# A change to a kernel

A Trainium2 kernel in raw Bass. Each change is traced through the code before it is run; then its result is given, and at the end why.

## The inputs

From the reference program:

~~~python
kernel_name = 'mk_hybrid_d1_jaxref_r4_0cc6c8'
~~~

The reference program's inputs, by name, type and shape:

~~~text
L0_attn_a_hidden_states: float32 [4, 1024, 512]
L0_attn_a_Wq: float32 [512, 512]
L0_attn_a_Wk: float32 [512, 512]
L0_attn_a_Wv: float32 [512, 512]
L0_attn_a_Wo: float32 [512, 512]
L0_attn_a_gamma: float32 [32]
L0_attn_a_beta: float32 [32]
L0_attn_b_Wqkv_w: float32 [576, 512]
L0_attn_b_Wqkv_b: float32 [576]
L0_attn_b_out_w: float32 [512, 512]
L0_attn_b_out_b: float32 [512]
L0_ffn_W_gate: float32 [16, 512]
L0_ffn_W_qkv: float32 [1536, 512]
~~~

## The kernel

This version passes the check below. Parts that the changes do not touch are left out, as marked.

~~~python
from contextlib import ExitStack
import concourse.bass as bass
from concourse import mybir
F32 = mybir.dt.float32
F32R = mybir.dt.float32r
BF16 = mybir.dt.bfloat16
ALU = mybir.AluOpType
ACT = mybir.ActivationFunctionType
AX_X = mybir.AxisListType.X
P = 128
B, T, C = 4, 1024, 512
HEADS, D = 16, 32
HG = P // D
NG = HEADS // HG
KC = C // P
NT = T // P
CHUNK = 512
NC = T // CHUNK
TPC = CHUNK // P
# ... lines 20 to 22 left out
DMA = 16
SLOTS = 5
# ... lines 25 to 33 stand in the diff
    (0, "A", [(0, 0, 512, 0)]),
    (0, "A", [(1, 128, 384, 0)]),
# ... lines 36 to 44 left out
NKB = len(KEY_BURSTS)
FULL = [n for n, burst in enumerate(KEY_BURSTS) if burst[1] == "B"]
ROW_BURSTS = [
# ... lines 48 to 55 left out
    [(7, 0, 4, 0)],
    [(7, 1, 4, 0)],
# ... lines 58 to 68 stand in the diff
    return max(P * (kb - TPC * c) - q0, 0)
def parts_of(part):
    bursts = [n for n, burst in enumerate(KEY_BURSTS) if burst[1] == part]
# ... lines 72 to 74 left out
        for kb, q0, width, col in KEY_BURSTS[n][2]:
# ... lines 76 to 80 left out
def norm_events(s):
    events = [("load", s, t) for t in range(TILES)] + [("stats", s, t) for t in range(TILES - 1)]
    for t in range(NT):
        if t + TILES - 1 < NT:
            events.append(("stats", s, t + TILES - 1))
        events.append(("ln", s, t))
        if t + TILES < NT:
# ... lines 88 to 110 stand in the diff
def weight(event, kinds):
    if event[0] == "more":
        return weight(event[1], kinds)
# ... lines 114 to 121 stand in the diff
        return [(("rs", ph, c), 3)]
    if kind == "mqa":
        return [(("rs", ph, c), 3), (("rw", ph, c), 6)]
    return [(("nrm", ph, c), 2)]
def phase(kinds, ph):
    s = ph // NG
    at = [[] for _ in range(HALVES)]
# ... lines 129 to 133 left out
    if kinds[s] != "squared":
        at[3].insert(0, ("mxt", ph, 1))
    if more:
# ... lines 137 to 157 stand in the diff
    queue = [(e, since, until) for part, since, until in work for e in in_halves(part, kinds)]
    events, carry = [], 0.0
# ... lines 160 to 162 left out
        for e, _, until in queue:
# ... lines 164 to 172 left out
def two_banks(events):
    placed, ended, since = [], set(), {}
    def end(e):
        since.pop(e, None)
        ended.add(e)
        placed.append(e)
        for other in since:
            since[other] += 1
    for e in events:
        starts = e[0] == "more" or e[0] in UNITS and e not in since and e not in ended
        while starts and since and (len(since) == 2 or since[next(iter(since))]):
            end(next(iter(since)))
        if e[0] == "more":
            since[e[1]] = 0
            placed.append(e)
        elif e[0] not in UNITS:
            placed.append(e)
        elif e not in ended:
            end(e)
    return placed
# ... lines 193 to 202 stand in the diff
                events.append(("mxr", 0, 0))
            if n == 6:
# ... lines 205 to 211 stand in the diff
        outs = []
        if s:
            outs = [("rload", s - 1, t) for t in range(TILES)]
# ... lines 215 to 237 stand in the diff
    events += [("av", last, "C"), ("sm", last, "C")] + [e for e, _ in sums_done(kinds[-1], last, 1)]
# ... lines 239 to 245 stand in the diff
    def next(self):
        self.n += 1
        return self.n
class Signals:
    def __init__(self, nc, ctx):
        self.all = []
        def sem(name):
            self.all.append(ctx.enter_context(nc.semaphore(name)))
            return self.all[-1]
        self.loaded = sem("loaded")
        self.built = sem("built")
        self.cleared = sem("cleared")
# ... lines 258 to 263 left out
        self.normed = sem("normed")
        self.work_ready = [sem(f"work_ready{n}") for n in range(2)]
        self.work_free = [sem(f"work_free{n}") for n in range(2)]
        self.keys_scored = sem("keys_scored")
# ... lines 268 to 274 stand in the diff
        self.max_split = sem("max_split")
        self.logits_ready = sem("logits_ready")
        self.gate_exp = sem("gate_exp")
        self.picked = sem("picked")
# ... lines 279 to 282 left out
        self.key_squares = sem("key_squares")
        self.query_squares = sem("query_squares")
# ... lines 285 to 291 left out
def make_constants(nc, ctx, sg):
    def sb(name, shape, dt=F32):
# ... lines 294 to 299 stand in the diff
        "ones16": sb("ones16", [P, P], BF16),
        "head_mean": sb("head_mean", [P, HG, D]),
        "head_eps": sb("head_eps", [P, HG, D]),
# ... lines 303 to 307 left out
    with nc.Block() as block:
        @block.gpsimd
        def _(pool):
# ... lines 311 to 326 left out
            pool.affine_select(out=k["head_mean"][:], in_=k["head_mean"][:], compare_op=ALU.is_ge, fill=0.0, base=0,
                               pattern=[[-D, HG], [0, D]], channel_multiplier=1).then_inc(sg.built, 1)
            pool.wait_ge(sg.built, 7)
# ... lines 330 to 335 stand in the diff
    nc.all_engine_barrier(sems_to_clear=sg.range)
    return k
def load_rows(w):
    return w.rearrange("(kc p) n -> p kc n", p=P)
def prepare_squared(nc, sg, k, psum, w, dram):
    with ExitStack() as ctx:
        def sb(name, shape, dt=F32):
            return ctx.enter_context(nc.sbuf_tensor(name, shape, dt))
# ... lines 344 to 362 left out
            dve.tensor_copy(w["feature_bias"][:], psum[:, 0, 0:1])
# ... lines 364 to 408 left out
def act_buffers(nc, ctx, soft):
    tag = "soft" if soft else "squared"
    def sb(name, shape, dt=F32):
        return ctx.enter_context(nc.sbuf_tensor(f"{name}_{tag}", shape, dt))
    m = {
        "tiles": sb("tiles", [P, TILES, C]),
        "rest": sb("rest", [P, TILES, C]),
        "stats": sb("stats", [P, NT, 6]),
        "mean_var": sb("mean_var", [P, NT, 2]),
        "var_eps": sb("var_eps", [P, NT]),
# ... lines 419 to 438 stand in the diff
        for name in ("logit_max", "exp_sum", "top", "best"):
            m[name] = sb(name, [P, NT])
        m["picking"] = sb("picking", [P, 2, C])
        m["k_token"] = sb("k_token", [P, NT, HG, D])
        m["inverse"] = sb("inverse", [P, 2, NT, HEADS])
        m["few_inverse"] = sb("few_inverse", [P, TPC, HG])
# ... lines 445 to 454 stand in the diff
def act_program(nc, sg, k, psum, m, weights, stages, source, result):
    kinds = [kind for kind, _ in stages]
    soft = kinds[0] != "squared"
    events = plan(kinds)
# ... lines 459 to 463 left out
    bursts = [e for e in events if e[0] in ("keys", "rows")]
    burst_number = {e: n for n, e in enumerate(bursts)}
    of_kind = {}
    for e in bursts:
        of_kind[e] = sum(o[0] == e[0] for o in of_kind)
    order = {name: [e for e in events if e[0] == name] for name in
             ("load", "rload", "stats", "out", "mxr", "krep", "vst", "ksq", "qsq", "kvar", "vscale", "nrm", "rs", "rw", "gate")}
    order["split"] = [e for e in events if e[0] in ("q", "q2", "k2", "ks", "kt")]
# ... lines 472 to 477 stand in the diff
    def w_of(s):
        return weights[kinds[s]]
    def bank(e):
        return unit[e] % 2
    def wait_work(eng, e):
        eng.wait_ge(sg.work_ready[bank(e)], unit[e] // 2 + 1)
    def wait_free(eng, e):
        eng.wait_ge(sg.work_free[bank(e)], unit[e] // 2 + 1)
    def score_bank(e, i):
        return 2 + 2 * ((2 * burst_number[e] + i // 2) % 3) + i % 2
    def score_pair(e, a):
        first = score_bank(e, 2 * a)
# ... lines 490 to 494 left out
    def wait_slot(eng, ph, n):
        before = NKB * ph + n - SLOTS
        if before >= 0:
            old, burst = divmod(before, NKB)
            part = KEY_BURSTS[burst][1]
            if soft and part == "B":
                wait_work(eng, ("av", old, part))
                eng.wait_ge(sg.probs_added, additions(old, burst))
            else:
                wait_work(eng, ("sm", old, part))
    def y_of(ph):
# ... lines 506 to 524 stand in the diff
        return (NT * s + t) // TILES + 1
    def tile_of(tensor, t):
        return tensor[:, P * t:P * t + P]
# ... lines 528 to 532 left out
        return sum(kind_of(stage_of(o)) in kind for o in order[name][:place[e]])
    def stage_of(e):
        return e[1] // NG if e[0] in ("rs", "rw") else e[1]
    with nc.Block() as block:
        @block.sync
        def _(sp):
            for e in events:
                u = e[0]
                if u == "load":
                    _, s, t = e
                    at = tile_slot(s, t)
                    if tile_uses(s, t) > 1:
                        wait_work(sp, ("ln", *divmod(NT * s + t - TILES, NT)))
# ... lines 546 to 551 stand in the diff
                    if tile_uses(s, t) > 1:
                        sp.wait_ge(sg.stored[at], DMA * (tile_uses(s, t) - 1))
                    sp.dma_start(m["rest"][:, at, :], rows_of(source, s, t)).then_inc(sg.rest_in[at], DMA)
                elif u == "out":
                    _, s, t = e
                    at = tile_slot(s, t)
# ... lines 558 to 565 left out
        def _(pool):
            steps = Count()
            def then(ins):
                ins.then_inc(sg.pool_step, 1)
                pool.wait_ge(sg.pool_step, steps.next())
            def square(out, x):
                then(pool.tensor_tensor(out, x[:, HIGH].bitcast(F32), x[:, LOW].bitcast(F32), ALU.add))
# ... lines 573 to 579 stand in the diff
                if u == "stats":
                    _, s, t = e
                    pool.wait_ge(sg.variance, place[e] + 1)
# ... lines 583 to 586 left out
                elif u == "keys":
                    _, ph, n = e
                    c, part, parts = KEY_BURSTS[n]
                    if part != "B":
                        pool.wait_ge(sg.probs_ready, 2 * (of_kind[e] + 1))
                        for kb, q0, _, col in parts:
                            first = col + behind(c, kb, q0)
# ... lines 594 to 597 left out
                    elif soft and n > FULL[0]:
# ... lines 599 to 604 left out
                        pool.tensor_tensor(m["full_sum"][:], before, slot(ph, n)[:], ALU.add).then_inc(sg.probs_added, 1)
                elif u == "mxr":
                    _, ph, c = e
                    pool.wait_ge(sg.row_max, place[e] + 1)
# ... lines 609 to 621 stand in the diff
                    some = slice(TPC * c, TPC * c + TPC)
                    pool.tensor_copy(m["k_token"][:, some, 1:HG, :],
                                     m["k_token"][:, some, 0:1, :].broadcast_to([P, TPC, HG - 1, D])).then_inc(sg.replicated, 1)
# ... lines 625 to 630 left out
                elif u == "ksq":
                    _, ph, c = e
# ... lines 633 to 645 stand in the diff
                    pool.wait_ge(sg.key_weights, NC * (ph + 1))
                    for n in range(NT // 2):
                        wait_free(pool, ("v2", s, g // 2, n))
                    values = m["v"][:, v_of(ph), :, P * (g % 2):P * (g % 2) + P].rearrange("p t (i d) -> p t i d", d=D)
# ... lines 650 to 653 left out
                    x = m["rest"][:, tile_slot(s, t), :]
# ... lines 655 to 662 left out
                    x = m["rest"][:, tile_slot(s, t), :]
                    pool.wait_ge(sg.rest_in[tile_slot(s, t)], DMA * tile_uses(s, t))
                    pool.tensor_tensor(x, x, weights["mqa"]["bo"][:], ALU.add).then_inc(sg.biased, 1)
        @block.scalar
        def _(act):
            def take_out(e, out, source, bias=None):
                wait_work(act, e)
                if bias is None:
                    ins = act.activation(out, source, ACT.Copy)
                else:
                    ins = act.activation(out, source, ACT.Identity, bias=bias)
                ins.then_inc(sg.work_free[bank(e)], 1)
            for e in events:
                u = e[0]
                if u == "keys":
                    _, ph, n = e
                    c, part, parts = KEY_BURSTS[n]
                    width = sum(p[2] for p in parts)
                    wait_slot(act, ph, n)
                    for a in range(2):
                        act.wait_ge(sg.keys_scored, 2 * of_kind[e] + a + 1)
                        act.activation(slot(ph, n)[:, 2 * a:2 * a + 2, 0:width], score_pair(e, a)[:, :, 0:width],
                                       ACT.Exp if soft else ACT.Square, scale=SCALE).then_inc(sg.probs_ready, 1)
                elif u == "ln":
                    _, s, t = e
                    if s and t == 0:
# ... lines 689 to 700 stand in the diff
                    take_out(e, m["v_parts"][:, e[2]], work[:, bank(e), :])
                elif u == "gate_exp":
                    act.wait_ge(sg.logits_ready, sum(o[1] < e[1] for o in order["gate"]) + 1)
# ... lines 704 to 710 stand in the diff
                    if ph >= Y_RING and part == "A":
                        wait_work(act, ("out", (ph - Y_RING) // NG, NT - 1))
                    take_out(e, y_of(ph)[:, CHUNK * c:CHUNK * c + CHUNK], work[:, bank(e), :])
                elif u == "sm" and e[2] != "C":
                    _, ph, part = e
# ... lines 716 to 723 left out
        def _(dve):
            steps = Count()
# ... lines 726 to 731 stand in the diff
                t, n = e[2], place[e]
                if n >= 2:
# ... lines 734 to 741 left out
            for e in events:
# ... lines 743 to 757 left out
                    dve.tensor_reduce(m["minus_max"][:, c].rearrange("p t i -> p i t"),
                                      m["maxima"][:, ph % 2, :, TPC * c:TPC * c + TPC, 0:c + 1],
                                      AX_X, ALU.max, negate=True).then_inc(sg.row_max, 1)
                elif u == "stats":
# ... lines 762 to 768 left out
                    dve.tensor_scalar(m["minus_mean"][:, t:t + 1], m["mean_var"][:, t, 0:1], -1.0, None, ALU.mult)
# ... lines 770 to 782 stand in the diff
                    wait_work(dve, e)
# ... lines 784 to 823 left out
                    dve.tensor_tensor(out, out, weights["mqa"]["bv"][:, None, :].broadcast_to([P, TPC, D]), ALU.add)\
# ... lines 825 to 877 left out
                elif u == "out":
                    _, s, t = e
                    wait_work(dve, e)
                    x = m["rest"][:, tile_slot(s, t), :]
# ... lines 882 to 890 left out
                    else:
                        if kind_of(s) == "mqa":
                            dve.wait_ge(sg.biased, earlier("out", e, "mqa") + 1)
                        else:
                            dve.wait_ge(sg.rest_in[tile_slot(s, t)], DMA * tile_uses(s, t))
                        dve.tensor_tensor(x, work[:, bank(e), :], x, ALU.add).then_inc(sg.work_free[bank(e)], 1)
        @block.tensor
# ... lines 898 to 903 stand in the diff
                    begun.add(e)
                    return terms[:len(terms) // 2]
                return terms[len(terms) // 2:] if e in begun else terms
            def free(e):
                if unit[e] >= 2 and e not in begun:
                    pe.wait_ge(sg.work_free[bank(e)], unit[e] // 2)
                return work[:, bank(e), :]
            def ready(e, ins):
                if not opening:
                    ins.then_inc(sg.work_ready[bank(e)], 1)
            def need(e):
# ... lines 915 to 925 stand in the diff
                    ins = pe.matmul(out, wt[:, kc, cols], m["xnT"][:, kc, CHUNK * c:CHUNK * c + CHUNK],
# ... lines 927 to 938 left out
            for event in events:
# ... lines 940 to 942 left out
                if u == "keys":
                    _, ph, n = e
# ... lines 945 to 995 stand in the diff
                    numbers, products = parts_of(part)
# ... lines 997 to 1001 left out
                    if u == "av" and g == 0 and soft:
                        if kind_of(s) == "gated":
                            pe.wait_ge(sg.picked, place["vall", s, NT - 1] + 1)
                        else:
                            pe.wait_ge(sg.biased_values, place["vst", s, NC - 1] + 1)
                    if not soft:
                        pe.wait_ge(sg.values_scaled, ph + 1)
# ... lines 1009 to 1015 stand in the diff
                        for i in range(HG):
                            ins = pe.matmul(out[D * i:D * i + D, :], k["ones"][:], m["full_sum"][:, i, :], start=True, stop=True)
                        products = []
                    for x, (kb, q0, width, n, col) in share(products, e, opening):
                        for i in range(HG):
                            if u == "sm":
                                left = k["ones"][:] if soft else m["key_weight"][:, ph % NG, kb, i:i + 1].broadcast_to([P, D])
                            elif soft:
                                left = m["v"][:, s % 2, kb, :]
                            else:
                                left = m["v"][:, v_of(ph), kb, P * (g % 2) + D * i:P * (g % 2) + D * i + D]
# ... lines 1027 to 1078 left out
                        ins = pe.matmul(out[:, HG * t:HG * t + HG], tile_of(m["key_square"][:, c], t), k["head_mean"][:, :, 0],
                                        start=True, stop=True)
                    ready(e, ins)
                elif u == "kt":
                    _, s, c = e
                    out = free(e)
                    pe.wait_ge(sg.replicated, place["krep", s, c] + 1)
                    for t in range(TPC):
                        ins = pe.transpose(tile_of(out, t), m["k_token"][:, TPC * c + t].rearrange("p r d -> p (r d)"), k["ident"][:])
# ... lines 1088 to 1097 stand in the diff
                    out = free(e)
                    need(("sm", ph, "AC"[c]))
# ... lines 1100 to 1123 left out
                            ins = pe.transpose(tile_of(out, g), y, k["ident"][:])
# ... lines 1125 to 1128 left out
def build(nc, dram, out):
    with ExitStack() as ctx:
        sg = Signals(nc, ctx)
        psum = ctx.enter_context(nc.psum_tensor("banks", [P, 8, CHUNK], F32))
        k = make_constants(nc, ctx, sg)
        for stages in (FIRST_ACT, SECOND_ACT):
            with ExitStack() as own:
                def plain(name, shape):
                    return own.enter_context(nc.sbuf_tensor(name, shape, F32))
# ... lines 1138 to 1158 left out
    mqa, gated = a("attn_b_Wqkv_w").T, a("ffn_W_qkv").T
# ... lines 1160 to 1172 left out
    for kind in ("squared", "gated", "mqa"):
# ... lines 1174 to 1179 left out
~~~

## The check

Each version is built for the chip and then run in the instruction-level simulator with its race detector on. The run must end, and the outputs must be finite and agree with the reference within bounds. A version can fail by a data race, a semaphore race, a deadlock, NaN or inf, wrong values, a read of memory that it has not written, or a refusal by the build. The simulator fills memory that was never written with NaN and refuses most reads of bytes that still belong to an earlier tile.

## Change 1, to the kernel above

~~~diff
--- before.py
+++ after.py
@@ -25,9 +25,10 @@
 TILES = 3
 Y_RING = 5
 V_RING = 3
-QK_RING = 3
+STACKS = 3
+STACK = 3 * D
 HIGH, LOW = 0, 1
-PAIRS = [(HIGH, HIGH), (HIGH, LOW), (LOW, HIGH)]
+QUERY_ROWS, KEY_ROWS = (HIGH, HIGH, LOW), (HIGH, LOW, HIGH)
 FIRST_ACT = [("squared", b) for b in range(B)]
 SECOND_ACT = [(kind, b) for kind in ("gated", "mqa", "gated") for b in range(B)]
 KEY_BURSTS = [
@@ -58,11 +59,11 @@
 ]
 NRB = len(ROW_BURSTS)
 HALVES = 2 * NKB
-VALUES_AT = {"C": 0, "A": 6, "B": 14}
-WEIGHT = {"keys": 1.0, "rows": 0.9, "av": 3.2, "sm": 3.2, "q": 3.5, "q2": 3.5, "k2": 3.5, "kvar": 0.9, "v2": 3.5,
+VALUES_AT = {"C": 1, "A": 7, "B": 15}
+WEIGHT = {"keys": 1.0, "rows": 0.9, "av": 2.4, "sm": 2.4, "q": 3.5, "q2": 3.5, "k2": 3.5, "kvar": 0.9, "v2": 3.5,
           "ln": 0.9, "gt": 1.9, "gtt": 0.9, "kall": 3.5, "vall": 3.5, "kt": 0.9, "ks": 3.5, "vs": 1.9, "vst": 0.9,
           "mxt": 0.3, "rs": 0.9, "rw": 0.9}
-HALVED = ("av", "sm", "q", "q2", "k2", "v2", "ks", "kall", "vall")
+HALVED = ("q", "q2", "k2", "v2", "ks", "kall", "vall")
 UNITS = ("av", "sm", "q", "q2", "k2", "kvar", "v2", "ln", "gt", "gtt", "kall", "vall", "kt", "ks", "vs", "vst",
          "mxt", "rs", "rw", "out")
 def behind(c, kb, q0):
@@ -88,23 +89,25 @@
             events.append(("load", s, t + TILES))
     return events
 def features(ph):
-    return [(u, ph, c) for c in range(NC) for u in ("q2", "k2", "ksq")] + [("kvar", ph, c) for c in range(NC)] + [("vscale", ph)]
+    made = [[("q2", ph, c), ("qsq", ph, c), ("k2", ph, c), ("ksq", ph, c), ("kvar", ph, c)] for c in range(NC)]
+    return made[0], made[1] + [("vscale", ph)]
+def queries(kind, ph):
+    if kind == "squared":
+        return features(ph)
+    return [("q", ph, 0)], [("q", ph, 1)]
 def keys_and_values(kind, s):
     if kind == "squared":
         values = [("v2", s, pair, n) for pair in range(2) for n in range(NT // 2)]
-        return values[:NT // 2], [features(4 * s), features(4 * s + 1)], values[NT // 2:]
-    queries = [[("q", 4 * s + g, c) for c in range(NC)] for g in range(2)]
+        return values[:NT // 2], values[NT // 2:]
     if kind == "gated":
         first = [("gt", s, 0), ("gt", s, 1), ("gtt", s, 0), ("gtt", s, 1), ("gate", s), ("gate_exp", s), ("gate_value", s)]
         first += [("kall", s, t) for t in range(NT)]
         first.insert(len(first) - 2, ("krep", s, 0))
         first += [("krep", s, 1), ("kt", s, 0), ("kt", s, 1)]
-        return first, queries, [("vall", s, t) for t in range(NT)]
+        return first, [("vall", s, t) for t in range(NT)]
     first = [("ks", s, 0), ("ks", s, 1)]
-    return first, queries, [("vs", s, 0), ("vs", s, 1), ("vst", s, 0), ("vst", s, 1)]
+    return first, [("vs", s, 0), ("vs", s, 1), ("vst", s, 0), ("vst", s, 1)]
 def halved(event, kinds):
-    if event[0] == "sm":
-        return event[2] != "B" or kinds[event[1] // NG] == "squared"
     return event[0] in HALVED or event[0] == "out" and kinds[event[1]] != "gated"
 def in_halves(events, kinds):
     return [e for event in events for e in ([("more", event)] if halved(event, kinds) else []) + [event]]
@@ -114,8 +117,8 @@
     share = 0.5 if halved(event, kinds) else 1.0
     if event[0] == "out":
         return share * (0.9 if kinds[event[1]] == "gated" else 3.5)
-    if event[0] in ("av", "sm"):
-        return share * (0.9 if share == 1.0 else 3.3 if event[2] == "B" else 2.4)
+    if event[0] in ("av", "sm") and event[2] == "B":
+        return 0.9 if event[0] == "sm" and kinds[event[1] // NG] != "squared" else 3.3
     return share * WEIGHT.get(event[0], 0.0)
 def sums_done(kind, ph, c):
     if kind == "gated":
@@ -137,21 +140,16 @@
         at[5].append(("mxr", ph + 1, 0))
         at[8].append(("mxt", ph + 1, 0))
         at[19].append(("mxr", ph + 1, 1))
-    if kinds[s] == "squared":
-        at[1].append(("qsq", ph, 0))
-        at[7].append(("qsq", ph, 1))
     for part in ("C", "A", "B"):
         of = ph - 1 if part == "C" else ph
         if of < 0:
             continue
         h = VALUES_AT[part]
-        for u, first in (("av", h), ("sm", h + 2)):
-            pieces = in_halves([(u, of, part)], kinds)
-            for n, event in enumerate(pieces):
-                at[first + n].append(event)
+        at[h].append(("av", of, part))
+        at[h + 1 if part == "B" else h].append(("sm", of, part))
         if part != "B":
             for event, later in sums_done(kinds[of // NG], of, 0 if part == "A" else 1):
-                at[h + 3 + later].append(event)
+                at[h + 1 + later].append(event)
     return at
 def spread(kinds, halves, work):
     fixed = [sum(weight(e, kinds) for e in h) for h in halves]
@@ -193,10 +191,10 @@
 def plan(kinds):
     stages = len(kinds)
     soft = kinds[0] != "squared"
-    keys, queries, values = keys_and_values(kinds[0], 0)
-    events = norm_events(0) + keys + queries[0]
+    keys, values = keys_and_values(kinds[0], 0)
+    events = norm_events(0) + keys + queries(kinds[0], 0)[0] + queries(kinds[0], 0)[1]
     if soft:
-        rest = values + queries[1]
+        rest = values + queries(kinds[0], 1)[0]
         for n in range(max(NRB, len(rest))):
             events += [("rows", 0, n)] * (n < NRB) + rest[n:n + 1]
             if n == 3:
@@ -205,7 +203,7 @@
                 events.append(("mxt", 0, 0))
         events.append(("mxr", 0, 1))
     else:
-        events += values + queries[1]
+        events += values
     values = []
     for s in range(stages):
         halves = [h for g in range(NG) for h in phase(kinds, NG * s + g)]
@@ -215,23 +213,31 @@
             for t in range(NT):
                 outs += [("out", s - 1, t)] + [("rload", s - 1, t + TILES)] * (t + TILES < NT)
         half = next((n for n, e in enumerate(outs) if e == ("out", s - 1, TPC)), 0)
-        if kinds[s] == "squared":
-            queries = [features(4 * s + 2), features(4 * s + 3)]
+        work = [(values, 0, VALUES_AT["A"] - 1)]
+        values, later = [], []
+        if s + 1 < stages:
+            keys, values = keys_and_values(kinds[s + 1], s + 1)
+        if soft:
+            def made(g, c):
+                if 4 * s + g >= 4 * stages:
+                    return []
+                return [(queries(kinds[s + g // NG], 4 * s + g)[c], HALVES * (g - 2) + 6 * c, HALVES * (g - 1) - 2 + 6 * c)]
+            work += made(1, 1) + [(outs[:half], 0, HALVES)] + made(2, 0) + [(outs[half:], 9, HALVES + 5)] + made(2, 1) + made(3, 0)
+            work += made(3, 1)
+            if values:
+                work += [(norm_events(s + 1), 0, NG * HALVES), (keys, 0, 3 * HALVES - 2)] + made(4, 0) + made(4, 1)
+                work += [(values[:len(values) // 2], 2 * HALVES, NG * HALVES)] + made(5, 0)
+                values = values[len(values) // 2:]
         else:
-            queries = [[("q", 4 * s + g, c) for c in range(NC)] for g in (2, 3)]
-        work = [(values, 0, VALUES_AT["A"] - 1), (queries[0], 0, HALVES - 2 if soft else 2 * HALVES - 2), (outs[:half], 0, HALVES),
-                (outs[half:], 9, HALVES + 5), (queries[1], HALVES, 2 * HALVES - 2 if soft else 3 * HALVES - 2)]
-        values = []
-        if s + 1 < stages:
-            keys, queries, values = keys_and_values(kinds[s + 1], s + 1)
-            work.append((norm_events(s + 1), 0, NG * HALVES))
-            if soft:
-                work += [(keys, 0, 3 * HALVES - 2), (queries[0], 2 * HALVES, 3 * HALVES - 1),
-                         (values[:len(values) // 2], 2 * HALVES, NG * HALVES), (queries[1], 3 * HALVES, NG * HALVES - 2)]
-                values = values[len(values) // 2:]
-            else:
-                work += [(keys, 2 * HALVES, NG * HALVES), (queries[0], 2 * HALVES, NG * HALVES - 2),
-                         (values, 2 * HALVES + 3, NG * HALVES), (queries[1], 3 * HALVES, NG * HALVES)]
+            def made(g, c):
+                if 4 * s + g >= 4 * stages:
+                    return []
+                return [(queries("squared", 4 * s + g)[c], HALVES * (g - 1) + 13 * c, HALVES * g + 6 * c - 2)]
+            work += [(outs[:half], 0, HALVES)] + made(1, 0) + [(outs[half:], 9, HALVES + 5)] + made(1, 1) + made(2, 0) + made(2, 1)
+            work += made(3, 0) + made(3, 1)
+            if values:
+                work += [(norm_events(s + 1), 0, NG * HALVES), (keys, 2 * HALVES, NG * HALVES), (values, 2 * HALVES + 3, NG * HALVES)]
+                work += made(4, 0) + made(4, 1)
                 values = []
         events += spread(kinds, halves, work)
     last = NG * stages - 1
@@ -239,7 +245,29 @@
     events += [("rload", stages - 1, t) for t in range(TILES)]
     for t in range(NT):
         events += [("out", stages - 1, t)] + [("rload", stages - 1, t + TILES)] * (t + TILES < NT)
-    return two_banks(events)
+    return stacked(two_banks(events), soft)
+def stacked(events, soft):
+    ends = {}
+    for n, (c, part, parts) in enumerate(KEY_BURSTS):
+        ends["q", c] = n
+        for kb, _, _, _ in parts:
+            ends["k", kb // TPC] = n
+    waiting, placed, passed = [], [], set()
+    for e in events:
+        placed.append(e)
+        if e[0] in ("q", "q2", "k2"):
+            u, ph, c = e
+            number = NC * ph + c - STACKS
+            old, chunk = divmod(number, NC)
+            waiting.append((("stack", e), ("keys", old, ends[u[0], chunk]) if number >= 0 else None))
+        elif e[0] == "mxt":
+            placed.append(("shifted", e))
+        elif e[0] == "keys":
+            passed.add(e)
+        while waiting and (waiting[0][1] is None or waiting[0][1] in passed):
+            placed.append(waiting.pop(0)[0])
+    assert not waiting
+    return placed
 class Count:
     def __init__(self):
         self.n = 0
@@ -268,7 +296,10 @@
         self.probs_ready = sem("probs_ready")
         self.probs_masked = sem("probs_masked")
         self.probs_added = sem("probs_added")
+        self.ones_stacked = sem("ones_stacked")
         self.high_ready = sem("high_ready")
+        self.stacked = [sem(f"stacked{n}") for n in range(2)]
+        self.shifted = [sem(f"shifted{n}") for n in range(NC)]
         self.rows_scored = sem("rows_scored")
         self.maxima_ready = sem("maxima_ready")
         self.row_max = sem("row_max")
@@ -294,6 +325,7 @@
         return ctx.enter_context(nc.sbuf_tensor(name, shape, dt))
     k = {
         "ident": sb("ident", [P, P]),
+        "ident_r": sb("ident_r", [P, P], F32R),
         "ident16": sb("ident16", [P, P], BF16),
         "mask": sb("mask", [P, P], BF16),
         "ones": sb("ones", [P, D]),
@@ -330,6 +362,7 @@
             pool.affine_select(out=k["head_mean"][:], in_=k["head_mean"][:], compare_op=ALU.is_ge, fill=0.0,
                                base=D - 1, pattern=[[D, HG], [0, D]], channel_multiplier=-1).then_inc(sg.built, 1)
             pool.wait_ge(sg.built, 8)
+            pool.tensor_copy(k["ident_r"][:], k["ident"][:])
             pool.tensor_tensor(k["centre"][:], k["ident"][:], k["head_mean"][:].rearrange("p i d -> p (i d)"),
                                ALU.subtract)
             pool.tensor_scalar(k["head_eps"][:], k["head_mean"][:], EPS, None, ALU.mult)
@@ -419,20 +452,20 @@
         "minus_mean": sb("minus_mean", [P, NT]),
         "rstd": sb("rstd", [P, NT]),
         "xnT": sb("xnT", [P, KC, T]),
-        "q": sb("q", [P, QK_RING, 2, T], F32R),
+        "q": sb("q_stack", [P, STACKS, HG, CHUNK], F32R),
+        "pair": sb("pair", [P, 2, 2, CHUNK], F32R),
         "y": sb("y", [P, Y_RING, T]),
         "sums": sb("sums", [P, NC, CHUNK]),
         "probs": sb("probs", [P, SLOTS, HG, CHUNK]),
     }
     if soft:
-        m["k"] = sb("k", [P, 2, 2, T], F32R)
+        m["k"] = sb("k_stack", [P, 2, T], F32R)
         m["full_sum"] = sb("full_sum", [P, HG, CHUNK])
         m["v"] = sb("v", [P, 2, NT, D])
         m["maxima"] = sb("maxima", [P, 2, HG, NT, 2])
         m["minus_max"] = sb("minus_max", [P, NC, TPC, HG])
-        m["rest_max"] = sb("rest_max", [P, TPC, HG])
-        m["shift_cols"] = sb("shift_cols", [P, NC, TPC, HG, D], BF16)
-        m["shift"] = sb("shift", [P, 2, NC, CHUNK], BF16)
+        m["shift_cols"] = sb("shift_cols", [P, NC, TPC, HG, D], F32R)
+        m["shift"] = sb("shift", [P, NC, CHUNK], F32R)
         m["logit_parts"] = m["v_parts"] = sb("side_parts", [P, NC, CHUNK])
         for name in ("raw_logits", "logits", "g_exp", "is_max", "chosen", "gate"):
             m[name] = sb(name, [P, NT, HEADS])
@@ -445,10 +478,10 @@
         m["wide_inverse"] = sb("wide_inverse", [P, TPC, HG, D])
         m["scaled_out"] = sb("scaled_out", [P, 2, C])
     else:
-        m["k"] = sb("k", [P, QK_RING, 2, T], F32R)
+        m["k"] = sb("k_stack", [P, STACKS, HG, CHUNK], F32R)
         m["v"] = sb("v", [P, V_RING, NT, 2 * P])
         m["key_square"] = sb("key_square", [P, NC, CHUNK])
-        m["query_square"] = sb("query_square", [P, NC, CHUNK])
+        m["query_square"] = sb("query_square", [P, 2, NC, CHUNK])
         m["var_sum"] = sb("var_sum", [P, TPC, HG])
         m["key_weight"] = sb("key_weight", [P, NG, NT, HG])
     return m
@@ -472,6 +505,9 @@
     order["picks"] = [e for e in events if e[0] in ("kall", "vall")]
     place = {e: n for name in order if name != "split" for n, e in enumerate(order[name])}
     high_parts = {e: n + 1 for n, e in enumerate(order["split"])}
+    movers = [e for e in events if e[0] in ("q", "q2", "k2")]
+    before_by_two = {e: movers[n - 2] for n, e in enumerate(movers)}
+    moved = {e: n for n, e in enumerate(movers)}
     work = psum[:, 0:2]
     def kind_of(s):
         return kinds[s]
@@ -506,19 +542,22 @@
         return m["y"][:, ph % Y_RING, :]
     def v_of(ph):
         return (ph // 2) % V_RING
-    def q_of(ph):
-        return m["q"][:, ph % QK_RING]
-    def k_of(ph):
-        return m["k"][:, (ph // NG) % 2] if soft else m["k"][:, ph % QK_RING]
-    def split_target(e):
-        u, x, c = e
-        cols = slice(CHUNK * c, CHUNK * c + CHUNK)
+    def q_stack(ph, c, i, first, width, rows):
+        return m["q"][0:rows, (NC * ph + c) % STACKS, i, first:first + width]
+    def k_stack(ph, i, first, width, rows):
+        if soft:
+            return m["k"][0:rows, (ph // NG) % 2, first:first + width]
+        c, first = divmod(first, CHUNK)
+        return m["k"][0:rows, (NC * ph + c) % STACKS, i, first:first + width]
+    def pair_of(e):
+        return m["pair"][:, moved[e] % 2]
+    def wait_stack(eng, e):
+        eng.wait_ge(sg.stacked[moved[e] % 2], DMA * HG * len(QUERY_ROWS) * (moved[e] // 2 + 1))
+    def bias_of(e):
+        u, x, _ = e
         if u == "q":
-            bias = weights["mqa"]["bq"][:, x % NG:x % NG + 1] if kind_of(x // NG) == "mqa" else None
-            return q_of(x)[:, :, cols], bias
-        if u in ("q2", "k2"):
-            return (q_of(x) if u == "q2" else k_of(x))[:, :, cols], weights["squared"]["feature_bias"][:, 0:1]
-        return k_of(NG * x)[:, :, cols], weights["mqa"]["bk"][:, 0:1] if u == "ks" else None
+            return weights["mqa"]["bq"][:, x % NG:x % NG + 1] if kind_of(x // NG) == "mqa" else None
+        return weights["squared"]["feature_bias"][:, 0:1]
     def tile_slot(s, t):
         return (NT * s + t) % TILES
     def tile_uses(s, t):
@@ -546,6 +585,29 @@
                     if s >= B:
                         sp.wait_ge(sg.stored[tile_slot(s - B, t)], DMA * tile_uses(s - B, t))
                     sp.dma_start(m["tiles"][:, at, :], rows_of(source, s, t)).then_inc(sg.tile_in[at], DMA)
+                elif u == "stack":
+                    made = e[1]
+                    name, ph, c = made
+                    number = NC * ph + c
+                    wait_free(sp, made)
+                    if number >= STACKS:
+                        old, chunk = divmod(number - STACKS, NC)
+                        last = max(n for n, burst in enumerate(KEY_BURSTS)
+                                   if (burst[0] if name[0] == "q" else burst[2][0][0] // TPC) == chunk)
+                        sp.wait_ge(sg.keys_scored, 2 * (of_kind["keys", old, last] + 1))
+                    stack = m[name[0]]
+                    for i in range(HG):
+                        for x, a in enumerate(QUERY_ROWS if name[0] == "q" else KEY_ROWS):
+                            sp.dma_start(stack[D * x:D * x + D, number % STACKS, i, :].bitcast(F32),
+                                         pair_of(made)[D * i:D * i + D, a, :].bitcast(F32))\
+                                .then_inc(sg.stacked[moved[made] % 2], DMA)
+                elif u == "shifted":
+                    _, ph, c = e[1]
+                    wait_free(sp, e[1])
+                    for i in range(HG):
+                        sp.dma_start(m["q"][STACK:STACK + 2, (NC * ph + c) % STACKS, i, :].bitcast(F32),
+                                     m["shift"][D * i:D * i + 2, c, :].bitcast(F32))\
+                            .then_inc(sg.shifted[c], DMA)
                 elif u == "rload":
                     _, s, t = e
                     at = tile_slot(s, t)
@@ -573,7 +635,8 @@
                 return pool.tensor_tensor(out, out, out, ALU.mult)
             if soft:
                 for c in range(NC):
-                    pool.memset(m["shift_cols"][:, c].rearrange("p t i d -> p (t i d)"), 0.0).then_inc(sg.cleared, 1)
+                    pool.tensor_scalar(m["shift_cols"][:, c], k["ones"][:, None, None, :].broadcast_to([P, TPC, HG, D]), 0.0, None,
+                                       ALU.mult).then_inc(sg.cleared, 1)
                 pool.wait_ge(sg.cleared, NC)
             for e in events:
                 u = e[0]
@@ -609,13 +672,10 @@
                     if place[e] >= NC:
                         before = order["mxr"][place[e] - NC]
                         wait_work(pool, ("mxt", before[1], before[2]))
-                    exact, cols, left = m["minus_max"][:, c], m["shift_cols"][:, c], m["rest_max"][:]
-                    then(pool.tensor_copy(cols[:, :, :, 0], exact))
-                    then(pool.tensor_tensor(left, exact, cols[:, :, :, 0], ALU.subtract))
-                    then(pool.tensor_copy(cols[:, :, :, 1], left))
-                    then(pool.tensor_tensor(left, left, cols[:, :, :, 1], ALU.subtract))
-                    pool.tensor_copy(cols[:, :, :, 2], left).then_inc(sg.max_split, 1)
-                    pool.wait_ge(sg.max_split, place[e] + 1)
+                    exact, cols = m["minus_max"][:, c], m["shift_cols"][:, c]
+                    then(pool.tensor_copy(cols[:, :, :, HIGH], exact))
+                    pool.tensor_tensor(cols[:, :, :, LOW], exact, cols[:, :, :, HIGH].bitcast(F32), ALU.subtract)\
+                        .then_inc(sg.max_split, 1)
                 elif u == "krep":
                     _, s, c = e
                     pool.wait_ge(sg.picked, place["kall", s, TPC * c + TPC - 1] + 1)
@@ -633,13 +693,13 @@
                     wait_free(pool, ("k2", ph, c))
                     if ph:
                         wait_work(pool, ("kvar", ph - 1, c))
-                    square(m["key_square"][:, c], k_of(ph)[:, :, CHUNK * c:CHUNK * c + CHUNK]).then_inc(sg.key_squares, 1)
+                    square(m["key_square"][:, c], pair_of(("k2", ph, c))).then_inc(sg.key_squares, 1)
                 elif u == "qsq":
                     _, ph, c = e
                     wait_free(pool, ("q2", ph, c))
-                    if ph:
-                        wait_work(pool, ("sm", ph - 1, "AB"[c]))
-                    square(m["query_square"][:, c], q_of(ph)[:, :, CHUNK * c:CHUNK * c + CHUNK]).then_inc(sg.query_squares, 1)
+                    if ph >= 2:
+                        wait_work(pool, ("sm", ph - 2, "AB"[c]))
+                    square(m["query_square"][:, ph % 2, c], pair_of(("q2", ph, c))).then_inc(sg.query_squares, 1)
                 elif u == "vscale":
                     _, ph = e
                     s, g = divmod(ph, NG)
@@ -689,12 +749,24 @@
                         wait_work(act, ("q" if soft else "k2", 4 * s - 1, NC - 1))
                     take_out(e, m["xnT"][:, :, P * t:P * t + P], work[:, bank(e), :].rearrange("p (kc q) -> p kc q", kc=KC))
                 elif u in ("q", "q2", "k2", "ks", "kt"):
-                    out, bias = split_target(e)
                     wait_work(act, e)
+                    if u in ("ks", "kt"):
+                        out = m["k"][0:STACK, e[1] % 2, CHUNK * e[2]:CHUNK * e[2] + CHUNK]
+                        source = work[0:STACK, bank(e), :]
+                        bias = weights["mqa"]["bk"][0:STACK, 0:1] if u == "ks" else None
+                    else:
+                        out, source, bias = pair_of(e)[:, HIGH], work[:, bank(e), :], bias_of(e)
+                        if moved[e] >= 2:
+                            old = before_by_two[e]
+                            wait_stack(act, old)
+                            if old[0] == "q2":
+                                act.wait_ge(sg.query_squares, place["qsq", old[1], old[2]] + 1)
+                            elif old[0] == "k2":
+                                act.wait_ge(sg.key_squares, place["ksq", old[1], old[2]] + 1)
                     if bias is None:
-                        act.activation(out[:, HIGH], work[:, bank(e), :], ACT.Copy).then_inc(sg.high_ready, 1)
+                        act.activation(out, source, ACT.Copy).then_inc(sg.high_ready, 1)
                     else:
-                        act.activation(out[:, HIGH], work[:, bank(e), :], ACT.Identity, bias=bias).then_inc(sg.high_ready, 1)
+                        act.activation(out, source, ACT.Identity, bias=bias).then_inc(sg.high_ready, 1)
                 elif u == "gt":
                     take_out(e, m["logit_parts"][:, e[2]], work[:, bank(e), :])
                 elif u == "vs":
@@ -704,7 +776,9 @@
                     act.activation(m["g_exp"][:], m["logits"][:], ACT.Exp).then_inc(sg.gate_exp, 1)
                 elif u == "mxt":
                     _, ph, c = e
-                    take_out(e, m["shift"][:, ph % 2, c], work[:, bank(e), :].bitcast(BF16)[:, 0:CHUNK])
+                    if place["mxr", ph, c] >= NC:
+                        act.wait_ge(sg.shifted[c], DMA * HG * (place["mxr", ph, c] // NC))
+                    take_out(e, m["shift"][:, c], work[:, bank(e), :])
                 elif u == "av" and e[2] != "C":
                     _, ph, part = e
                     c = "AB".index(part)
@@ -726,6 +800,10 @@
             def then(ins):
                 ins.then_inc(sg.vector_step, 1)
                 dve.wait_ge(sg.vector_step, steps.next())
+            if soft:
+                for n in range(2):
+                    dve.tensor_copy(m["k"][STACK:STACK + 2, n, :], k["ones"][STACK:STACK + 2, 0:1].broadcast_to([2, T]))\
+                        .then_inc(sg.ones_stacked, 1)
             def each(x):
                 return x[:, :, None].broadcast_to([P, NT, HEADS])
             def pick(e, weight_of, out):
@@ -770,13 +848,17 @@
                     dve.tensor_scalar(m["var_eps"][:, t:t + 1], m["mean_var"][:, t, 1:2], EPS, None, ALU.add)\
                         .then_inc(sg.variance, 1)
                 elif u in ("q", "q2", "k2", "ks", "kt"):
-                    out, bias = split_target(e)
                     dve.wait_ge(sg.high_ready, high_parts[e])
+                    if u in ("ks", "kt"):
+                        high = low = m["k"][D:2 * D, e[1] % 2, CHUNK * e[2]:CHUNK * e[2] + CHUNK]
+                        source = work[D:2 * D, bank(e), :]
+                        bias = weights["mqa"]["bk"][D:2 * D, 0:1] if u == "ks" else None
+                    else:
+                        high, low, source, bias = pair_of(e)[:, HIGH], pair_of(e)[:, LOW], work[:, bank(e), :], bias_of(e)
                     if bias is None:
-                        ins = dve.tensor_tensor(out[:, LOW], work[:, bank(e), :], out[:, HIGH].bitcast(F32), ALU.subtract)
+                        ins = dve.tensor_tensor(low, source, high.bitcast(F32), ALU.subtract)
                     else:
-                        ins = dve.scalar_tensor_tensor(out[:, LOW], work[:, bank(e), :], bias, out[:, HIGH].bitcast(F32),
-                                                       ALU.add, ALU.subtract)
+                        ins = dve.scalar_tensor_tensor(low, source, bias, high.bitcast(F32), ALU.add, ALU.subtract)
                     ins.then_inc(sg.work_free[bank(e)], 1)
                 elif u == "gtt":
                     _, s, c = e
@@ -898,6 +980,8 @@
         def _(pe):
             known = set()
             begun = set()
+            if soft:
+                pe.wait_ge(sg.ones_stacked, 2)
             def share(terms, e, opening):
                 terms = list(enumerate(terms))
                 if opening:
@@ -915,11 +999,15 @@
                 if e not in known:
                     known.add(e)
                     wait_free(pe, e)
-            def need_pairs(e):
-                for use in (2 * burst_number[e], 2 * burst_number[e] + 1):
-                    if use >= 3:
-                        old = bursts[(use - 3) // 2]
-                        pe.wait_ge(sg.probs_ready if old[0] == "keys" else sg.maxima_ready, 2 * of_kind[old] + (use - 3) % 2 + 1)
+            def need_stack(e):
+                if e not in known:
+                    known.add(e)
+                    wait_stack(pe, e)
+            def need_pair(e, a):
+                use = 2 * burst_number[e] + a
+                if use >= 3:
+                    old = bursts[(use - 3) // 2]
+                    pe.wait_ge(sg.probs_ready if old[0] == "keys" else sg.maxima_ready, 2 * of_kind[old] + (use - 3) % 2 + 1)
             def channel_product(e, c, wt, cols):
                 out = free(e)
                 for kc, _ in share(range(KC), e, opening):
@@ -945,51 +1033,40 @@
                     c, part, parts = KEY_BURSTS[n]
                     s = ph // NG
                     if n in (0, 3):
-                        need(("q" if soft else "q2", ph, c))
+                        need_stack(("q" if soft else "q2", ph, c))
                         if soft:
-                            need(("mxt", ph, c))
+                            pe.wait_ge(sg.shifted[c], DMA * HG * (place["mxr", ph, c] // NC + 1))
                             need(("kt" if kind_of(s) == "gated" else "ks", s, c))
-                        else:
-                            need(("k2", ph, c))
-                    need_pairs(e)
-                    for kb, q0, width, col in parts:
-                        if soft:
-                            for i in range(HG):
-                                pe.matmul(psum[:, score_bank(e, i), col:col + width], k["ones16"][D * i:D * i + D, :],
-                                          m["shift"][D * i:D * i + D, ph % 2, c, q0:q0 + width], start=True, stop=False)
-                        for x, (a, b) in enumerate(PAIRS):
-                            for i in range(HG):
-                                ins = pe.matmul(psum[:, score_bank(e, i), col:col + width],
-                                                k_of(ph)[D * i:D * i + D, a, P * kb:P * kb + P],
-                                                q_of(ph)[D * i:D * i + D, b, CHUNK * c + q0:CHUNK * c + q0 + width],
-                                                start=(x == 0 and not soft), stop=(x == len(PAIRS) - 1))
-                                if i % 2 and kb == parts[-1][0] and x == len(PAIRS) - 1:
-                                    ins.then_inc(sg.keys_scored, 1)
+                    if not soft:
+                        need_stack(("k2", ph, parts[0][0] // TPC))
+                    rows = STACK + 2 if soft else STACK
+                    for a in range(2):
+                        need_pair(e, a)
+                        for kb, q0, width, col in parts:
+                            for i in (2 * a, 2 * a + 1):
+                                ins = pe.matmul(psum[:, score_bank(e, i), col:col + width], k_stack(ph, i, P * kb, P, rows),
+                                                q_stack(ph, c, i, q0, width, rows), start=True, stop=True)
+                        ins.then_inc(sg.keys_scored, 1)
                 elif u == "rows":
                     _, ph, n = e
                     s = ph // NG
                     for t, p, blocks, col in ROW_BURSTS[n]:
-                        need(("q", ph, t // TPC))
+                        need_stack(("q", ph, t // TPC))
                         need(("kt" if kind_of(s) == "gated" else "ks", s, p))
-                    need_pairs(e)
-                    for t, p, blocks, col in ROW_BURSTS[n]:
-                        diagonal = p == t // TPC
-                        final = (t, p, blocks, col) == ROW_BURSTS[n][-1]
-                        for x, (a, b) in enumerate(PAIRS):
-                            for i in range(HG):
+                    for a in range(2):
+                        need_pair(e, a)
+                        for t, p, blocks, col in ROW_BURSTS[n]:
+                            diagonal = p == t // TPC
+                            for i in (2 * a, 2 * a + 1):
                                 ins = pe.matmul(psum[:, score_bank(e, i), col:col + P * blocks],
-                                                q_of(ph)[D * i:D * i + D, a, P * t:P * t + P],
-                                                k_of(ph)[D * i:D * i + D, b, CHUNK * p:CHUNK * p + P * blocks],
-                                                start=(x == 0), stop=(x == len(PAIRS) - 1 and not diagonal))
-                                if x == len(PAIRS) - 1 and final and not diagonal and i % 2:
-                                    ins.then_inc(sg.rows_scored, 1)
-                        if diagonal:
+                                                q_stack(ph, t // TPC, i, P * (t % TPC), P, STACK),
+                                                k_stack(ph, i, CHUNK * p, P * blocks, STACK), start=True, stop=not diagonal)
                             last = col + P * blocks_seen(t, p, blocks)
-                            for i in range(HG):
-                                ins = pe.matmul(psum[:, score_bank(e, i), last - P:last], k["ident16"][:], k["mask"][:],
-                                                start=False, stop=True)
-                                if i % 2 and final:
-                                    ins.then_inc(sg.rows_scored, 1)
+                            for i in (2 * a, 2 * a + 1):
+                                if diagonal:
+                                    ins = pe.matmul(psum[:, score_bank(e, i), last - P:last], k["ident16"][:], k["mask"][:],
+                                                    start=False, stop=True)
+                        ins.then_inc(sg.rows_scored, 1)
                 elif u in ("av", "sm"):
                     _, ph, part = e
                     s, g = divmod(ph, NG)
@@ -1009,7 +1086,7 @@
                         c = "ABB".index(part) if part != "C" else 1
                         if u == "sm" and part != "C" and fresh:
                             pe.wait_ge(sg.query_squares, place["qsq", ph, c] + 1)
-                            pe.matmul(out, k["head_eps"][:].rearrange("p i d -> p (i d)"), m["query_square"][:, c],
+                            pe.matmul(out, k["head_eps"][:].rearrange("p i d -> p (i d)"), m["query_square"][:, ph % 2, c],
                                       start=True, stop=True)
                     if u == "sm" and soft and part == "B":
                         pe.wait_ge(sg.probs_added, additions(ph, FULL[-1]))
@@ -1088,10 +1165,11 @@
                     ready(e, ins)
                 elif u == "mxt":
                     _, ph, c = e
-                    out = free(e).bitcast(BF16)
+                    out = free(e)
                     pe.wait_ge(sg.max_split, place["mxr", ph, c] + 1)
                     for t in range(TPC):
-                        ins = pe.transpose(tile_of(out, t), m["shift_cols"][:, c, t].rearrange("p i d -> p (i d)"), k["ident16"][:])
+                        ins = pe.matmul(tile_of(out, t), m["shift_cols"][:, c, t].rearrange("p i d -> p (i d)"),
+                                        k["ident_r"][:], start=True, stop=True)
                     ready(e, ins)
                 elif u == "rs":
                     _, ph, c = e
~~~

### Trace

1. Hunks in order.
- Constants: `QK_RING` gives way to `STACKS = 3`, `STACK = 96`, `QUERY_ROWS`, `KEY_ROWS`. `VALUES_AT` and the weights move; `av`/`sm` are no longer halved.
- Plan: `features` per chunk, `queries`, `made` windows, `stacked()` adding "stack" and "shifted" events.
- Semaphores `ones_stacked`, `stacked[2]`, `shifted[2]`; constant `ident_r`.
- Buffers: `q`/`k` stacks, `pair`, F32R `shift_cols`/`shift`, `query_square` doubled.
- SP: DMAs for stack and shifted. Pool: clear, two-part split, squares from `pair`. ACT/DVE: split into `pair`, or into `k` directly. PE: scores with 96 or 98 rows, `need_pair`, `mxt` as matmul.

2. Arithmetic. Query rows are (H,H,L) and key rows (H,L,H), so one 96-row product gives HH+HL+LH, the old `PAIRS`. For `ks`/`kt`, ACT fills `m["k"][0:STACK]` with high, then DVE rewrites rows 32:64 with source minus high, giving (H,L,H). The old code used all four 32-row groups of this product, one per head, so `work` holds the replicas.

3. Shift. `shift_cols` columns HIGH=0 and LOW=1 of each 32 are written; the rest are zero from `tensor_scalar(..., 0.0, ...)`. The matmul with `ident_r` yields rows 32i and 32i+1. SP copies `shift[D*i:D*i+2, c]` to q rows 96:98, and k rows 96:98 are ones, written by DVE for both slots; PE waits `ones_stacked` at 2. All 98 rows have a writer. Rows 98:128 are never read.

4. Can `stacked[n]` be met by the wrong increments? One mover issues 4*3=12 DMAs, 192 in all. Mover 0 waits 192, mover 2 waits 384 on the same semaphore. The Trainium skill's DMA page warns that two DMAs in flight on one semaphore can fill each other's count. Here mover 2's DMAs follow `wait_free(sp, made)`, after ACT passed `wait_stack(act, old)` for mover 0, so the groups never overlap; inside a group only the full sum is awaited.

5. Reuse of `pair`. ACT waits for the stack of mover n-2 and for `query_squares` or `key_squares` of that mover. DVE writes LOW only after `high_ready`. SP and Pool read after `wait_free`, which DVE's last write raises. Every reader is covered.

6. Stack slots. Number `NC*ph+c`, slot mod 3. q (1,1) is number 3 and takes slot 0 from (0,0). SP waits `keys_scored` for the last burst of chunk 0. The rows bursts of that old phase precede its keys on PE, and the skill states matmuls complete in program order. For k in the squared act the last burst over that key chunk is awaited. The shifted rows go to a slot already handed over by the earlier stack event, which their own row maxima depended on.

7. `shifted[c]`: 4 DMAs, 64 per phase. PE waits `64*(place//2+1)`. ACT waits `64*(place//2)` before overwriting `shift[c]`, so phase 1's DMAs cannot start before phase 0's landed. No mixing.

8. Deadlock through ACT? ACT at mover n+2 waits for stack n, which may wait for a keys burst. Bursts seem to sit at even halves, NKB about 10, HALVES 20 (lines left out). Soft: q(2,0) may be placed in phase 0; its stack follows keys(0,9), near half 18; the next mover on its pair, q(3,0), has `since` 20. q(2,1) stacks after keys(1,2), near 24; q(3,1) has `since` 26. q(1,1) stacks near half 4; q(2,1) has `since` 6. Squared: k2(g,1) has `since` 13 past the phase start, after the burst that frees key chunk 0. The windows fit.

9. Prelude of the soft act: q(0,0), q(0,1), q(1,0) are numbers 0, 1, 2, so no stack wait; q(1,0) waits only for stack 0, already placed.

10. Squared `made(4, 1)` has `until` 4*20+4=84, beyond 80 halves. Is the remainder emitted? The body of `spread` is left out. If the rest is appended at the stage end, the events still precede keys of the next phase. This stays an open risk. Does `ln` of the next stage stay after the movers of this one? In `work` the norm events come after `made(3, 1)`, as they came after the last queries before.

11. Query squares: Pool waits `sm(ph-2, "AB"[c])`, and the buffer is indexed `ph % 2`; PE reads the same index. That `sm` is a phase earlier than the placement.

12. Moved `av`/`sm`. Squared keys burst 8 at about half 16 waits on ACT for sm B, now at 16. PE's scores of burst 8 do not need that ACT write, and av B at 15 is drained before it, so sm B can run. Burst 5 near half 10 needs sm A at 7. C at half 1 precedes burst 2.

13. Score banks. `need_pair(e, a)` waits for use-3, the previous owner of that pair of banks. Each `a` raises one increment on its last matmul, and consumers wait `2*of_kind+a+1`. In rows, the mask product follows its own start in the bank before another start there, so the skill's rule that `first_mm` clears the whole bank's bits loses nothing.

14. Operand rules. DVE starts at partitions 32 and 96, ACT at 0; `bias` and `high` share quadrant 1, and the other source is PSUM. DMAs bitcast both sides to F32, so there is no cast on SP, which the skill would forbid. Rounded data come from ACT, DVE and Pool writes to F32R.

15. Space. Squared: `pair` +8192, `query_square` +4096, `ident_r` +512 = +12800; printed act buffers total 189,344 bytes, and with four weights of 8192 and constants near 225,000. Soft: +8192-8192+2048+512-64 = +2496; printed buffers about 177,300, with weights of both kinds near 226,000. By the same estimate the old soft act was near 223,500 and built, which is above 208 KiB, so the effective limit seems larger. The weights are left out, so no total can be fixed and space stays a risk.

16. Weighing. No certain fault appears. The riskiest access is ACT's rewrite of `pair` while stack DMAs read it, closed by `wait_stack(act, old)`. Remaining doubts are the squared act's space and the hidden `spread` with `until` 84. The forecast is a pass.

Verdict before the run: it passes the check (chance of passing: 72 in 100).

### Result

The version passed the check. It also gave the right result on a Trainium2 chip.

## Why change 1 passed

A near version failed with a data race:

~~~text
RaceCondition: Serialization hazard (Pool instruction with Q7 core 6 reading SBUF partitions 96-111 then Pool instruction with Q7 core 0 reading SBUF partitions 96-111): the earlier instruction is Pool instruction #361 and engine Pool is only synchronized with Pool instructions through #359 when the current instruction issues; two Q7 cores both reading, or both writing, the same 16 SBUF partitions at the same time can corrupt data and hang the Pool engine (seen on trn2 hardware). Make the Pool engine wait for the earlier instruction's completion before it issues the current one.
Earlier instruction:
[cut]
~~~

From that version to this one (the hunks that bear on the fault; one other is left out):

~~~diff
--- before.py
+++ after.py
@@ -297,4 +297,5 @@
         self.probs_masked = sem("probs_masked")
         self.probs_added = sem("probs_added")
+        self.ones_stacked = sem("ones_stacked")
         self.high_ready = sem("high_ready")
         self.stacked = [sem(f"stacked{n}") for n in range(2)]
@@ -637,8 +638,5 @@
                     pool.tensor_scalar(m["shift_cols"][:, c], k["ones"][:, None, None, :].broadcast_to([P, TPC, HG, D]), 0.0, None,
                                        ALU.mult).then_inc(sg.cleared, 1)
-                for n in range(2):
-                    pool.tensor_copy(m["k"][STACK:STACK + 2, n, :], k["ones"][STACK:STACK + 2, 0:1].broadcast_to([2, T]))\
-                        .then_inc(sg.cleared, 1)
-                pool.wait_ge(sg.cleared, NC + 2)
+                pool.wait_ge(sg.cleared, NC)
             for e in events:
                 u = e[0]
@@ -803,4 +801,8 @@
                 ins.then_inc(sg.vector_step, 1)
                 dve.wait_ge(sg.vector_step, steps.next())
+            if soft:
+                for n in range(2):
+                    dve.tensor_copy(m["k"][STACK:STACK + 2, n, :], k["ones"][STACK:STACK + 2, 0:1].broadcast_to([2, T]))\
+                        .then_inc(sg.ones_stacked, 1)
             def each(x):
                 return x[:, :, None].broadcast_to([P, NT, HEADS])
@@ -979,4 +981,6 @@
             known = set()
             begun = set()
+            if soft:
+                pe.wait_ge(sg.ones_stacked, 2)
             def share(terms, e, opening):
                 terms = list(enumerate(terms))
~~~

The weakest place is the fill of key rows 96 and 97 with ones. In this version the Vector engine does it: `dve.tensor_copy(m["k"][STACK:STACK + 2, n, :], ...)`, each with `.then_inc(sg.ones_stacked, 1)`, and PE runs `pe.wait_ge(sg.ones_stacked, 2)` before any product. Later key writes touch rows `0:STACK` and `D:2 * D` only, so the ones last.

The near version made the same copy on Pool, right after the `shift_cols` fills and before any wait. Pool's cores count from the operand's start partition. A fill reads `k["ones"]` from partition 0, so core 6 holds 96-111; the copy starts at partition 96, so core 0 reads 96-111. The message names these two cores, with Pool synchronized only through #359 when #361 was the earlier instruction. The likely pair is the second `shift_cols` fill and the first ones copy. The rule comes from the message. The Trainium skill adds that consecutive Pool instructions are no barrier between cores.

What remains in that Pool preamble is two fills that start at partition 0, so each core keeps its own partitions, followed by `pool.wait_ge(sg.cleared, NC)`. The new `ident_r` copy also starts at 0.

The trace in hindsight. The forecast was right, but the trace did not meet the nearest risk. Step 3 found the writer of the ones and the PE wait, which closes the read of rows 96 and 97. Neither it nor step 14 asked what a start at partition 96 would mean on Pool. Step 16 named `pair` as riskiest; `wait_stack(act, old)` does close that.

The recount agrees: 192 per mover, 64 per phase for `shifted`, 84 for the `until` of `made(4, 1)`, 189,344, 12800 and 2496 bytes.

Step 8 rested on a guessed burst count and step 10 on the hidden `spread`. Step 15 rested on estimated weights and a guessed limit. The run settles all three doubts: the build had room and nothing hung.

To carry over. When a change adds a Pool instruction whose operand starts at a nonzero partition, map its cores from that start and compare them with the Pool instructions before it that no wait has closed. If work moves to another engine to avoid this, check that its reader waits on the new semaphore.
